# A change to a kernel

A Trainium2 kernel in raw Bass. Each change is traced through the code before it is run; then its result is given, and at the end why.

## The inputs

The reference program's inputs, by name, type and shape:

~~~text
L0_attn_x: float32 [8, 512, 128]
L0_attn_w_q: float32 [128, 1024]
L0_attn_w_kv: float32 [128, 2048]
L0_attn_w_out: float32 [1024, 128]
L0_attn_b_out: float32 [128]
L0_attn_sort_w: float32 [1, 12, 128, 64]
L0_ffn_attn_nw: float32 [128]
L0_ffn_attn_nb: float32 [128]
L0_ffn_wg: float32 [128, 8]
L0_ffn_inter_w: float32 [8, 128, 512]
L0_ffn_inter_b: float32 [8, 512]
L0_ffn_output_w: float32 [8, 512, 128]
L0_ffn_output_b: float32 [8, 128]
L0_ffn_res_inter_w: float32 [128, 512]
L0_ffn_res_inter_b: float32 [512]
L0_ffn_res_output_w: float32 [512, 128]
L0_ffn_res_output_b: float32 [128]
L0_ffn_res_coef: float32 [128, 2]
~~~

## The kernel

This version passes the check below. Parts that the changes do not touch are left out, as marked.

~~~python
from contextlib import ExitStack
import concourse.bass as bass
from concourse import mybir
F32 = mybir.dt.float32
BF16 = mybir.dt.bfloat16
I32 = mybir.dt.int32
ALU = mybir.AluOpType
ACT = mybir.ActivationFunctionType
AX_X = mybir.AxisListType.X
P = 128
TILES = 32
D = 128
DH = 64
HEADS = 16
LOCAL_HEADS = 4
SORT_HEADS = HEADS - LOCAL_HEADS
BUCKETS = 64
W = 8
SEQ = BUCKETS * W
TURNS = 4
TOK = 2 * SEQ
# ... lines 22 to 30 stand in the diff
OUT_OF_SEQUENCE = -1.0e30
def view(t, part, nparts, offset, dims):
    row = t.shape[1]
    return bass.AP(tensor=t, offset=part * row + offset, ap=[[row, nparts]] + dims)
def layer_norm_steps(nc, link, x, stats, small, n, eps, var_ready, wait_root):
    for t in range(n):
        last = nc.vector.bn_stats(stats[:, 6 * t:6 * t + 6], x(t))
    link(last)
    st = stats[:, 0:6 * n].rearrange("p (t s) -> p s t", s=6)
    mean, rstd, a, b, v = (small[:, i * TILES:i * TILES + n] for i in range(5))
    nc.vector.tensor_tensor(a, st[:, 1, :], st[:, 4, :], ALU.add)
    nc.vector.tensor_tensor(b, st[:, 1, :], st[:, 4, :], ALU.subtract)
    link(nc.vector.tensor_tensor(v, st[:, 2, :], st[:, 5, :], ALU.add))
    nc.vector.tensor_scalar(mean, a, 0.5, None, ALU.mult)
    nc.vector.tensor_scalar(v, v, 1.0 / D, eps, ALU.mult, ALU.add)
    link(nc.vector.tensor_tensor(b, b, b, ALU.mult))
    nc.vector.scalar_tensor_tensor(v, b, 0.25, v, ALU.mult, ALU.add).then_inc(var_ready, 1)
    wait_root()
    link(nc.vector.reciprocal(rstd, a))
    link(nc.vector.tensor_tensor(b, rstd, rstd, ALU.mult))
    link(nc.vector.tensor_tensor(b, b, v, ALU.mult))
    link(nc.vector.tensor_scalar(b, b, -0.5, 1.5, ALU.mult, ALU.add))
    link(nc.vector.tensor_tensor(rstd, rstd, b, ALU.mult))
def evacuations():
# ... lines 55 to 65 left out
    for i in range(UNITS + 4):
        if i % 4 == 0 and i < UNITS:
# ... lines 68 to 76 left out
def attention_block(nc, ctx, x_sb, A):
    def sb(name, cols, dt=F32):
        return ctx.enter_context(nc.sbuf_tensor(name, [P, cols], dt))
    def psum(name, cols):
        return ctx.enter_context(nc.psum_tensor(name, [P, cols], F32))
    def sem(name):
        return ctx.enter_context(nc.semaphore(name))
    JOBS, COUNT = evacuations()
    NJOBS = len(JOBS)
    AFTER_PROLOGUE = 1
    w_qkv = sb("w_qkv", 3 * 1024)
    w_out = sb("w_out", 8 * D)
    sort_w = sb("sort_w", SORT_HEADS * BUCKETS)
    bias_out = sb("bias_out", D)
# ... lines 91 to 97 stand in the diff
    k_nat = sb("k_nat", W * 256)
    v_re = sb("v_re", W * 256)
    feats_t = v_re
# ... lines 101 to 117 stand in the diff
    p_wide = sb("p_wide", GROUPS * P)
    stat = sb("stat", 64)
    rstat = sb("rstat", 3 * 16)
    bn = sb("bn", 6 * TILES)
    ln_small = sb("ln_small", 5 * TILES)
    xn_nat = vals[0]
# ... lines 124 to 130 stand in the diff
    consts_ready = sem("consts_ready")
    zeros_ready = sem("zeros_ready")
    pool_chain = sem("pool_chain")
    var_ready = sem("var_ready")
    root_ready = sem("root_ready")
    xn_ready = sem("xn_ready")
    xt_full = sem("xt_full")
    xt_done = sem("xt_done")
    xsum_ready = sem("xsum_ready")
    x_biased = sem("x_biased")
    cur_ready = sem("cur_ready")
    dve_chain = sem("dve_chain")
    r_link = sem("r_link")
    work_full = sem("work_full")
    work_act = sem("work_act")
    work_dve = sem("work_dve")
    r_exped = sem("r_exped")
    r_ready = sem("r_ready")
    own_loaded = sem("own_loaded")
    mixed_loaded = sem("mixed_loaded")
# ... lines 151 to 163 stand in the diff
    e_full = sem("e_full")
    e_done = sem("e_done")
    o_full = sem("o_full")
    o_done = sem("o_done")
    x_flat = x_sb
    xg = x_sb[:, :].rearrange("p (t d) -> p t d", d=D)
    def full(eng, it, name):
        eng.wait_ge(work_full, it * NJOBS + (JOBS[name][0] + 1))
    def emptied(eng, it, name):
        _, who, k = JOBS[name]
        s = work_act if who == "act" else work_dve
        eng.wait_ge(s, it * COUNT[who] + (AFTER_PROLOGUE + k + 1))
    def bank(name, cols=512):
        b = JOBS[name][0] % 2
        return b * 512
# ... lines 179 to 182 left out
    def _(sp):
# ... lines 184 to 188 left out
        sp.dma_start(sort_w[:, :].rearrange("p (h v) -> p h v", h=SORT_HEADS),
# ... lines 190 to 194 left out
        with sp.Fori(0, TURNS) as it:
            for c in range(CHUNKS):
                emptied(sp, it, ("v", c, 3))
                if c == 0:
                    for b in range(2):
                        for g in range(GROUPS):
                            lo = 1 if g == 0 else 0
                            hi = 9 if g == GROUPS - 1 else 10
                            src = BUCKETS * b + GROUPS * g - 1
                            sp.dma_start(view(vals_loc, lo * W, (hi - lo) * W, (b * GROUPS + g) * 256, [[1, 256]]),
                                         view(v_nat, src + lo, hi - lo, 0, [[256, W], [1, 256]])).then_inc(loc_loaded, 16)
                    continue
                dst = vals[(c - 1) % 2]
                for g in range(16):
                    sp.dma_start(view(dst, 0, 64, g * 256, [[1, 256]]),
                                 view(v_nat, 8 * g, 8, 0, [[256, W], [1, 256]])).then_inc(own_loaded, 16)
                emptied(sp, it, ("vr", c, 3))
                for g in range(16):
                    sp.dma_start(view(dst, 64, 64, g * 256, [[1, 256]]),
                                 view(v_re, 8 * g, 8, 0, [[256, W], [1, 256]])).then_inc(mixed_loaded, 16)
    @block.gpsimd
    def _(pool):
        done = [0]
        def link(ins):
            done[0] += 1
            ins.then_inc(pool_chain, 1)
            pool.wait_ge(pool_chain, done[0])
        nc.gpsimd.memset(ident[:, :], 0.0)
        nc.gpsimd.memset(mask_sort[:, :], 1.0)
# ... lines 224 to 241 stand in the diff
                                         base=55, pattern=[[0, W]], channel_multiplier=-1))
        nc.gpsimd.memset(vals_loc[:, :], 0.0).then_inc(zeros_ready, 1)
        pool.wait_ge(zeros_ready, 1)
        nc.gpsimd.memset(stat[:, :], 0.0).then_inc(consts_ready, 1)
        pool.wait_ge(xt_done, 2)
        nc.gpsimd.tensor_copy(xn_cur[:, :], xn_t[:, 0:TOK]).then_inc(cur_ready, 1)
        pool.wait_ge(xn_ready, 8)
        pool.wait_ge(w_loaded, 80)
# ... lines 250 to 258 stand in the diff
            act.wait_ge(var_ready, i + 1)
            nc.scalar.activation(ln_small[:, 2 * TILES:2 * TILES + 16], ln_small[:, 4 * TILES:4 * TILES + 16],
                                 ACT.Sqrt).then_inc(root_ready, 1)
        for n in range(prologue_jobs):
            act.wait_ge(xt_full, n + 1)
            nc.scalar.copy(xn_t[:, n * 512:n * 512 + 512],
                           work[:, (n % 2) * 512:(n % 2) * 512 + 512]).then_inc(xt_done, 1)
        act.sem_inc(work_act, AFTER_PROLOGUE)
        with act.Fori(0, TURNS) as it:
            def empty(name, dst, src):
                full(act, it, name)
                nc.scalar.copy(dst, src).then_inc(work_act, 1)
            def chunk(c):
                for n in range(4):
                    w = bank(("v", c, n))
                    empty(("v", c, n), v_nat[:, n * 512:n * 512 + 512], work[:, w:w + 512])
                for n in range(4):
                    pp, b = divmod(n, 2)
                    w = bank(("k", c, n))
                    if c == 0:
                        o = (pp * 2 + b) * PAD + W
                        empty(("k", c, n), keys_loc[:, o:o + SEQ], work[:, w:w + 512])
                    else:
                        empty(("k", c, n), k_t[:, n * 512:n * 512 + 512], work[:, w:w + 512])
                if c:
                    w = bank(("rt", c))
# ... lines 285 to 291 stand in the diff
                        empty(("kn", c, n), k_nat[:, n * 512:n * 512 + 512], work[:, w:w + 512])
                    act.wait_ge(keys_copied, it * 3 + c)
                    for n in range(4):
                        w = bank(("vr", c, n))
                        empty(("vr", c, n), view(v_re, 0, P, n * 64, [[256, W], [1, 64]]),
                              work[:, w:w + 512].rearrange("p (t d) -> p t d", t=W))
                    for n in range(4):
                        pp, half = divmod(n, 2)
                        w = bank(("kr", c, n))
                        empty(("kr", c, n), view(keys_t, 0, P, pp * 16 * P + 64 + half * 4, [[1, 4], [P, 16], [8, 8]]),
                              work[:, w:w + 512].rearrange("p (t g u) -> p t g u", t=4, g=16))
            for g in range(3):
# ... lines 304 to 328 stand in the diff
                    if u % 4 == 0 and c:
                        full(act, it, ("out", c - 1, 1))
                    act.wait_ge(o_full, it * UNITS + (u + 1))
                    nc.scalar.copy(att_t[:, pp * TOK + b * SEQ:pp * TOK + (b + 1) * SEQ], ps_o[:, :]).then_inc(o_done, 1)
    @block.vector
    def _(dve):
        done = [0]
        def link(ins):
            done[0] += 1
            ins.then_inc(dve_chain, 1)
            dve.wait_ge(dve_chain, done[0])
        for i in range(2):
            dve.wait_ge(x_loaded[i], 16)
            layer_norm_steps(nc, link, lambda t: xg[:, 16 * i + t, :], bn, ln_small, 16, 1e-5,
                             var_ready, lambda: dve.wait_ge(root_ready, i + 1))
            for t in range(16):
                T = 16 * i + t
                ins = nc.vector.tensor_scalar(xn_nat[:, T * D:T * D + D], xg[:, T, :], ln_small[:, t:t + 1],
                                              ln_small[:, TILES + t:TILES + t + 1], ALU.subtract, ALU.mult)
                if t % 4 == 3:
# ... lines 349 to 358 stand in the diff
            rmax, rsum, rinv = (rstat[:, 16 * k:16 * k + SORT_HEADS] for k in range(3))
            lw = [work[:, bank(("logits", g)):bank(("logits", g)) + (8, 4)[g] * 64].rearrange(
                "p (h v) -> p h v", v=BUCKETS) for g in range(2)]
            hs = [(0, 8), (8, 12)]
            R_LINKS = 4
# ... lines 364 to 372 stand in the diff
            rlink(0, nc.vector.tensor_reduce(rmax[:, 8:12], lw[1], AX_X, ALU.max))
            rlink(1, nc.vector.tensor_scalar(rmax, rmax, 0.0, None, ALU.max))
            for g, (a, b) in enumerate(hs):
                nc.vector.scalar_tensor_tensor(
# ... lines 377 to 403 stand in the diff
                        full(dve, it, ("out", c, n))
# ... lines 405 to 433 stand in the diff
                    nc.vector.tensor_reduce(ssum, sv, AX_X, ALU.add).then_inc(sum_done, 1)
                    dve.wait_ge(sum_done, it * UNITS + (u + 1))
                    nc.vector.reciprocal(sinv, ssum).then_inc(inv_done, 1)
                    dve.wait_ge(inv_done, it * UNITS + (u + 1))
# ... lines 438 to 443 stand in the diff
        for n in range(prologue_jobs):
            pe.wait_ge(xn_ready, n + 1)
            if n >= 2:
                pe.wait_ge(xt_done, n - 1)
            for t in range(4):
                T = 4 * n + t
                last = nc.tensor.transpose(work[:, (n % 2) * 512 + t * P:(n % 2) * 512 + t * P + P],
                                           xn_nat[:, T * D:T * D + D], ident[:, :])
            last.then_inc(xt_full, 1)
        pe.wait_ge(xt_done, prologue_jobs)
        pe.wait_ge(w_loaded, 80)
        with pe.Fori(0, TURNS) as it:
            def free_bank(name):
# ... lines 457 to 459 left out
                else:
                    pe.wait_ge(work_dve, it * COUNT["dve"] + AFTER_PROLOGUE)
            def chunk(c):
                if c == 0:
                    pe.wait_ge(cur_ready, it + 1)
                for n in range(4):
                    free_bank(("v", c, n))
                    w = bank(("v", c, n))
                    for h in range(2):
                        last = nc.tensor.matmul(work[:, w + h * 256:w + h * 256 + 256],
                                                view(xn_cur, 0, P, 2 * n + h, [[W, P]]),
                                                w_qkv[:, 2048 + c * 256:2048 + c * 256 + 256], start=True, stop=True)
                    last.then_inc(work_full, 1)
                def project(name, part):
                    for n in range(4):
                        free_bank((name, c, n))
                        w = bank((name, c, n))
                        pp, b = divmod(n, 2)
                        o = part * 1024 + (2 * c + pp) * P
                        nc.tensor.matmul(work[:, w:w + 512], w_qkv[:, o:o + P], xn_cur[:, b * SEQ:(b + 1) * SEQ],
                                         start=True, stop=True).then_inc(work_full, 1)
                project("k", 1)
                if c:
                    if c == 1:
                        pe.wait_ge(r_ready, it * 2 + 2)
                    free_bank(("rt", c))
                    w = bank(("rt", c))
                    for h in range(4):
                        hh = 4 * (c - 1) + h
                        last = nc.tensor.transpose(work[:, w + h * P:w + h * P + P], r_blk[:, hh * P:hh * P + P], ident[:, :])
                    last.then_inc(work_full, 1)
# ... lines 491 to 494 left out
                for n in range(4):
                    free_bank(("kn", c, n))
                    w = bank(("kn", c, n))
                    for t in range(2):
                        for pp in range(2):
                            last = nc.tensor.transpose(work[:, w + t * 256 + pp * P:w + t * 256 + pp * P + P],
                                                       view(k_t, 0, P, pp * TOK + 2 * n + t, [[W, P]]),
                                                       ident[:, :])
                    last.then_inc(work_full, 1)
                emptied(pe, it, ("rt", c))
                for h in range(4):
                    free_bank(("vr", c, h))
                    w = bank(("vr", c, h))
                    nc.tensor.matmul(work[:, w:w + 512], r_t[:, h * P:h * P + P],
                                     view(v_nat, 0, P, h * 64, [[256, W], [1, 64]]),
                                     start=True, stop=True).then_inc(work_full, 1)
                emptied(pe, it, ("kn", c, 3))
                for n in range(4):
                    pp, half = divmod(n, 2)
                    free_bank(("kr", c, n))
                    w = bank(("kr", c, n))
                    for t in range(4):
                        for j in range(2):
                            h = 2 * pp + j
                            o = (4 * half + t) * 256 + h * 64
                            last = nc.tensor.matmul(work[64 * j:64 * j + 64, w + t * P:w + t * P + P],
                                                    k_nat[:, o:o + 64], r_t[:, h * P:h * P + P], start=True, stop=True)
                    last.then_inc(work_full, 1)
            pe.wait_ge(xsum_ready, it + 1)
            for g in range(3):
                free_bank(("feats", g))
                w = bank(("feats", g))
                for h in range(4):
                    for part in range(2):
                        o = part * 1024 + (LOCAL_HEADS + 4 * g + h) * 64
                        last = nc.tensor.matmul(work[64 * part:64 * part + 64, w + h * P:w + h * P + P],
                                                w_qkv[:, o:o + 64], xsum_cur[:, :], start=True, stop=True)
                last.then_inc(work_full, 1)
            for g in range(2):
                free_bank(("logits", g))
                emptied(pe, it, ("feats", 1 + g))
                w = bank(("logits", g))
                for h in range((8, 4)[g]):
                    hh = 8 * g + h
                    last = nc.tensor.matmul(work[:, w + h * 64:w + h * 64 + 64], feats_t[:, hh * P:hh * P + P],
                                            sort_w[:, hh * 64:hh * 64 + 64], start=True, stop=True)
                last.then_inc(work_full, 1)
            for i in range(UNITS + 4):
                if i % 4 == 0 and i < UNITS:
                    chunk(i // 4)
                if i < UNITS:
                    c, pp, b = i // 4, i // 2 % 2, i % 2
                    if i % 4 == 0:
                        emptied(pe, it, ("kr", c, 3) if c else ("q", c, 3))
                        if c:
                            pe.wait_ge(keys_copied, it * 3 + c)
# ... lines 551 to 565 stand in the diff
                    pe.wait_ge(o_done, it * UNITS + (4 * c + 4))
                    for n in range(2):
                        free_bank(("out", c, n))
                        w = bank(("out", c, n))
                        for t in range(4):
                            for pp in range(2):
                                o = pp * TOK + (4 * n + t) * P
                                last = nc.tensor.matmul(work[:, w + t * P:w + t * P + P], att_t[:, o:o + P],
# ... lines 574 to 596 stand in the diff
                if 3 <= i <= UNITS + 2:
                    u = i - 3
                    c, pp, b = u // 4, u // 2 % 2, u % 2
                    if u == 0:
                        pe.wait_ge(loc_loaded, it * 256 + 256)
                    elif u % 4 == 0:
                        pe.wait_ge(own_loaded, it * 768 + 256 * c)
                        pe.wait_ge(mixed_loaded, it * 768 + 256 * c)
                    pe.wait_ge(e_done, it * UNITS + (u + 1))
                    if u:
                        pe.wait_ge(o_done, it * UNITS + u)
                    n = WIN if c == 0 else P
                    v = vals_loc if c == 0 else vals[(c - 1) % 2]
# ... lines 610 to 616 stand in the diff
def feed_forward_block(nc, ctx, x_sb, A, out):
    def sb(name, cols, dt=F32):
        return ctx.enter_context(nc.sbuf_tensor(name, [P, cols], dt))
    def psum(name, cols):
        return ctx.enter_context(nc.psum_tensor(name, [P, cols], F32))
    def sem(name):
        return ctx.enter_context(nc.semaphore(name))
    E = EXPERTS
    CH = INTER // P
    ROW = D + 4
    SLOTS = E * CAP
    TOKENS = TILES * P
    GRP = TOKENS // 512
    VEC = E * CH + CH + 2
# ... lines 631 to 642 left out
    cols = sb("cols", VEC)
    ident = sb("ident_b", P)
    before = sb("before", P, BF16)
# ... lines 646 to 656 left out
    s = {n: sb(n, TILES) for n in ("gmax", "cmax", "gsum", "csum", "top", "first", "slot", "kept", "lost", "share")}
# ... lines 658 to 666 left out
    ps_t = psum("ps_t", 1024)
    ps_h = psum("ps_h", 1024)
    ps_o = psum("ps_o_b", 1024)
    ps_g = psum("ps_g", 512)
    ps_l = psum("ps_l", 512)
# ... lines 672 to 716 left out
    def spread(name, n, off=0):
        return view(s[name], 0, P, off, [[1, TILES], [0, n]])
    block = ctx.enter_context(nc.Block())
    @block.sync
    def _(sp):
# ... lines 722 to 735 left out
        sp.dma_start(moe[0:TOKENS, :].rearrange("(t p) d -> p t d", p=P),
                     view(blank, 0, P, 0, [[ROW, TILES], [1, D]])).then_inc(moe_blank, 16)
        def load_weights(e, i):
            sp.dma_start(w1[i][:, :], A["inter_w"][bass.ds(e, 1), :, :].rearrange("a p n -> (a p) n")).then_inc(we_loaded[i], 16)
            sp.dma_start(w2[i][:, :].rearrange("p (c d) -> p c d", d=D),
                         A["output_w"][bass.ds(e, 1), :, :].rearrange("a (c p) d -> p (a c) d", p=P)).then_inc(we_loaded[i], 16)
        def load_rows(e, i):
            sp.dma_start(xe[i][:, :], disp[bass.ds(e * CAP, CAP), :].rearrange("(p j) r -> p (j r)", p=P)).then_inc(xe_loaded[i], 16)
# ... lines 744 to 748 left out
        with sp.Fori(0, E // 2 - 1) as turn:
# ... lines 750 to 767 left out
    def _(pool):
        done = [0]
        def link(ins):
            done[0] += 1
            ins.then_inc(pool_chain, 1)
            pool.wait_ge(pool_chain, done[0])
# ... lines 774 to 777 left out
        link(nc.gpsimd.memset(ident[:, :], 0.0))
        nc.gpsimd.iota(view(blank, 0, P, D, [[ROW * 4, E], [ROW, 4]]).bitcast(I32),
                       pattern=[[CAP, E], [1, 4]], base=TOKENS, channel_multiplier=4).then_inc(blank_ready, 1)
        nc.gpsimd.iota(view(rows, 0, P, D, [[ROW, TILES]]).bitcast(I32), pattern=[[P, TILES]], base=0,
                       channel_multiplier=1).then_inc(blank_ready, 1)
        nc.gpsimd.affine_select(out=ident[:, :], in_=ident[:, :], compare_op=ALU.not_equal, fill=1.0, base=0,
                                pattern=[[-1, P]], channel_multiplier=1)
        nc.gpsimd.affine_select(out=before[:, :], in_=before[:, :], compare_op=ALU.is_gt, fill=0.0, base=0,
                                pattern=[[1, P]], channel_multiplier=-1)
        nc.gpsimd.iota(slot_i[:, :], pattern=[[P, TILES]], base=SLOTS, channel_multiplier=1)
        nc.gpsimd.iota(counts_i[:, 0:E], pattern=[[-1, E]], base=E, channel_multiplier=0)
        link(nc.gpsimd.iota(counts_i[:, E:2 * E], pattern=[[CAP, E]], base=0, channel_multiplier=0))
# ... lines 790 to 792 left out
        for i in range(4):
            t = TILES // 4
            pool.wait_ge(y_ready, 1)
            nc.gpsimd.tensor_tensor(xg[:, t * i:t * i + t, :], xg[:, t * i:t * i + t, :], yg[:, t * i:t * i + t, :],
                                    ALU.add).then_inc(base_ready, 1)
# ... lines 798 to 800 left out
        for t in range(TILES):
            nc.gpsimd.indirect_dma_start(out=disp[:, :], out_offset=bass.IndirectOffsetOnAxis(ap=slot_i[:, t:t + 1], axis=0),
                                         in_=rows[:, t * ROW:t * ROW + ROW], in_offset=None).then_inc(scattered, 16)
        pool.wait_ge(moe_blank, 16)
        for e in range(E):
            i = e % 2
            pool.wait_ge(o_done, BANKS + GRP + 1 + e)
            for j in range(4):
                nc.gpsimd.indirect_dma_start(
                    out=moe[:, :],
                    out_offset=bass.IndirectOffsetOnAxis(ap=view(xe[i], 0, P, j * ROW + D, [[1, 1]]).bitcast(I32), axis=0),
                    in_=eo[i][:, j * D:j * D + D], in_offset=None).then_inc(sent[i], 16)
    def gelu_steps(act, base, i, bias):
        for c in range(CH):
            act.wait_ge(h_full, base + (c + 1))
# ... lines 816 to 818 left out
    def _(act):
# ... lines 820 to 825 left out
        nc.scalar.copy(cols[:, :], ps_l[:, 0:VEC]).then_inc(vecs_done, 1)
        act.wait_ge(vecs_done, 1)
        for n in range(GRP):
            act.wait_ge(t_full, n + 1)
            nc.scalar.activation(a_t[:, n * 512:n * 512 + 512], ps_t[:, (n % 2) * 512:(n % 2) * 512 + 512], ACT.Identity,
                                 scale=cols[:, c_nw:c_nw + 1], bias=cols[:, c_nb:c_nb + 1]).then_inc(t_done, 1)
        act.wait_ge(shift_ready, 1)
        nc.scalar.activation(gates[:, :], gates[:, :], ACT.Exp).then_inc(exp_ready, 1)
# ... lines 834 to 836 left out
        with act.Fori(0, E // 2) as turn:
            for i in range(2):
                act.wait_ge(xt_full, turn * 2 + (i + 1))
                nc.scalar.activation(xe_t[i][:, :], ps_t[:, i * 512:i * 512 + 512], ACT.Identity,
                                     scale=cols[:, c_nw:c_nw + 1], bias=cols[:, c_nb:c_nb + 1]).then_inc(xt_done, 1)
# ... lines 842 to 844 left out
    def _(dve):
        done = [0]
        def link(ins):
            done[0] += 1
            ins.then_inc(dve_chain, 1)
            dve.wait_ge(dve_chain, done[0])
# ... lines 851 to 853 left out
        for t in range(TILES):
            ins = nc.vector.tensor_scalar(yg[:, t, :], xg[:, t, :], ln_small[:, t:t + 1],
                                          ln_small[:, TILES + t:TILES + t + 1], ALU.subtract, ALU.mult)
        ins.then_inc(y_ready, 1)
# ... lines 858 to 861 left out
        for t in range(TILES):
            nc.vector.tensor_scalar(rg[:, t, 0:D], yg[:, t, :], ln_small[:, t:t + 1],
                                    ln_small[:, TILES + t:TILES + t + 1], ALU.subtract, ALU.mult).then_inc(rows_ready, 1)
# ... lines 865 to 870 left out
        nc.vector.tensor_tensor(gt[:, :, E:E + 2], lg[:, :, E:E + 2], spread("cmax", 2), ALU.subtract).then_inc(shift_ready, 1)
# ... lines 872 to 884 left out
        link(nc.vector.tensor_reduce(s["first"][:, :], w1v, AX_X, ALU.max))
        link(nc.vector.tensor_tensor(chv, w1v, spread("first", E), ALU.is_equal))
# ... lines 887 to 897 left out
        nc.vector.tensor_tensor(slot_i[:, :], s["slot"][:, :], s["lost"][:, :], ALU.add).then_inc(slots_ready, 1)
# ... lines 899 to 903 left out
        with dve.Fori(0, GRP // 2) as turn:
            for i in range(2):
                rv = res[i][:, :].rearrange("p (t d) -> p t d", d=D)
                dve.wait_ge(o_full, turn * 2 + (i + 1))
                nc.vector.tensor_tensor(rv, ps_o[:, i * 512:i * 512 + 512].rearrange("p (t d) -> p t d", d=D),
                                        view(res_b2, 0, P, 0, [[0, 4], [1, D]]), ALU.add).then_inc(o_done, 1)
                dve.wait_ge(o_done, turn * 2 + (BANKS + i + 1))
                c0 = s["csum"][:, bass.ds(turn * 8 + 4 * i, 4)].unsqueeze(2).to_broadcast([P, 4, D])
                nc.vector.tensor_tensor(rv, rv, c0, ALU.mult).then_inc(res_link, 1)
                dve.wait_ge(res_link, turn * 2 + (i + 1))
                xs = x_sb[:, bass.ds(turn * 1024 + 512 * i, 512)]
                nc.vector.tensor_tensor(xs, xs, res[i][:, :], ALU.add).then_inc(res_added, 1)
        with dve.Fori(0, E // 2) as turn:
            for i in range(2):
                dve.wait_ge(o_full, turn * 2 + (GRP + 1 + i))
                be = b2[:, bass.ds(turn * (2 * D) + i * D, D)].unsqueeze(1).to_broadcast([P, 4, D])
                nc.vector.tensor_tensor(eo[i][:, :].rearrange("p (t d) -> p t d", d=D),
                                        ps_o[:, i * 512:i * 512 + 512].rearrange("p (t d) -> p t d", d=D),
                                        be, ALU.add).then_inc(o_done, 1)
        dve.wait_ge(res_added, GRP)
        for i in range(4):
            dve.wait_ge(moe_in[i], 16)
            for t in range(TILES // 4 * i, TILES // 4 * (i + 1)):
                ins = nc.vector.scalar_tensor_tensor(xg[:, t, :], yg[:, t, :], s["share"][:, t:t + 1], xg[:, t, :],
                                                     ALU.mult, ALU.add)
            ins.then_inc(fin, 1)
    @block.tensor
    def _(pe):
        pe.wait_ge(consts_ready, 1)
        pe.wait_ge(weights_in, 64)
        nc.tensor.transpose(ps_l[:, 0:VEC], vecs[0:VEC, :], ident[0:VEC, 0:VEC]).then_inc(vecs_full, 1)
        pe.wait_ge(gate_in, 96)
        for n in range(GRP):
# ... lines 937 to 939 left out
            for t in range(4):
                T = 4 * n + t
                last = nc.tensor.transpose(ps_t[:, (n % 2) * 512 + t * P:(n % 2) * 512 + t * P + P], rg[:, T, 0:D],
                                           ident[:, :])
            last.then_inc(t_full, 1)
        for n in range(GRP):
            pe.wait_ge(t_done, n + 1)
            for T in range(4 * n, 4 * n + 4):
                last = nc.tensor.matmul(ps_g[:, T * (E + 2):(T + 1) * (E + 2)], a_t[:, T * P:T * P + P], w_gate[:, :],
                                        start=True, stop=True)
        last.then_inc(g_full, 1)
        pe.wait_ge(chosen_ready, 1)
        nc.tensor.matmul(ps_l[:, 64:64 + TILES * E], before[:, :], chosen_bf[:, :], start=True, stop=False)
        for k in range(1, TILES):
            last = nc.tensor.matmul(ps_l[:, 64 + k * E:64 + TILES * E], ones[:, :], chosen_bf[:, 0:(TILES - k) * E],
                                    start=False, stop=(k == TILES - 1))
        last.then_inc(l_full, 1)
        def inner(base, wa, moving):
            for c in range(CH):
                pe.wait_ge(h_done, base + (c + 1))
                nc.tensor.matmul(ps_h[:, (c % 2) * 512:(c % 2) * 512 + 512], wa[:, c * P:c * P + P], moving,
                                 start=True, stop=True).then_inc(h_full, 1)
        def outer(base, passes, i, wb):
            pe.wait_ge(h_done, base + (BANKS + CH))
            pe.wait_ge(o_done, passes + 1)
            for j in range(4):
                for c in range(CH):
                    last = nc.tensor.matmul(ps_o[:, i * 512 + j * D:i * 512 + j * D + D],
                                            h_t[i][:, c * 512 + j * P:c * 512 + j * P + P],
                                            wb[:, c * D:c * D + D], start=(c == 0), stop=(c == CH - 1))
            last.then_inc(o_full, 1)
        with pe.Fori(0, GRP // 2) as turn:
            for i in range(2):
                base = turn * (2 * CH) + CH * i
                inner(base, res_w1, a_t[:, bass.ds(turn * 1024 + 512 * i, 512)])
                outer(base, turn * 2 + i, i, res_w2)
        with pe.Fori(0, E // 2) as turn:
            for i in range(2):
                base = turn * (2 * CH) + (GRP * CH + CH * i)
                pe.wait_ge(xe_loaded[i], turn * 16 + 16)
                for j in range(4):
                    last = nc.tensor.transpose(ps_t[:, i * 512 + j * P:i * 512 + j * P + P],
                                               xe[i][:, j * ROW:j * ROW + D], ident[:, :])
                last.then_inc(xt_full, 1)
# ... lines 984 to 990 left out
def program(nc, A, out):
    with ExitStack() as outer:
        x_sb = outer.enter_context(nc.sbuf_tensor("x_sb", [P, TILES * D], F32))
# ... lines 994 to 1013 left out
~~~

## The check

Each version is built for the chip and then run in the instruction-level simulator with its race detector on. The run must end, and the outputs must be finite and agree with the reference within bounds. A version can fail by a data race, a semaphore race, a deadlock, NaN or inf, wrong values, a read of memory that it has not written, or a refusal by the build. The simulator fills memory that was never written with NaN and refuses most reads of bytes that still belong to an earlier tile.

## Change 1, to the kernel above

~~~diff
--- before.py
+++ after.py
@@ -22,9 +22,9 @@
 CHUNKS = 4
 UNITS = 16
 GROUPS = 8
-COMBOS = 2 * GROUPS
 WIN = 10 * W
-PAD = SEQ + 2 * W
+WIDE = 12 * W
+PAD = W + SEQ + 3 * W
 EXPERTS = 8
 CAP = 512
 INTER = 512
@@ -91,7 +91,6 @@
     xn_t = sb("xn_t", TILES * P)
     xn_cur = sb("xn_cur", TOK)
     xsum_cur = sb("xsum_cur", P)
-    r_exp = sb("r_exp", SORT_HEADS * BUCKETS)
     r_blk = sb("r_blk", SORT_HEADS * P)
     r_t = sb("r_t", 4 * P)
     v_nat = sb("v_nat", W * 256)
@@ -101,17 +100,16 @@
     k_t = v_re
     keys_t = sb("keys_t", 2 * 16 * P)
     keys_loc = sb("keys_loc", 4 * PAD)
-    q_t = sb("q_t", 2 * TOK)
+    q_diag = sb("q_diag", 4 * TOK)
     vals = [sb(f"vals{i}", 16 * 256) for i in range(2)]
     vals_loc = sb("vals_loc", 16 * 256)
     att_t = sb("att_t", 2 * TOK)
-    s_masked = [sb(f"s_masked{i}", COMBOS * 64) for i in range(2)]
-    p_t = [sb(f"p_t{i}", COMBOS * 64) for i in range(2)]
+    s_masked = sb("s_masked", GROUPS * P)
+    r_exp = s_masked[:, 0:SORT_HEADS * BUCKETS]
+    p_t = [sb(f"p_t{i}", GROUPS * P) for i in range(2)]
     ident = sb("ident", P)
     mask_sort = sb("mask_sort", 64)
-    mask_loc = sb("mask_loc", 64)
-    pick_sort = sb("pick_sort", 16)
-    pick_loc = sb("pick_loc", 24)
+    mask_loc = sb("mask_loc", WIDE)
     edge = sb("edge", GROUPS * 24)
     shifted = [sb(f"shifted{i}", GROUPS * 24) for i in range(2)]
     probs = [sb(f"probs{i}", GROUPS * 24) for i in range(2)]
@@ -124,7 +122,6 @@
     work = psum("work", 1024)
     ps_s = psum("ps_s", 1024)
     ps_e = psum("ps_e", 1024)
-    ps_c = psum("ps_c", 512)
     ps_o = psum("ps_o", 512)
     x_loaded = [sem(f"x_loaded{i}") for i in range(2)]
     w_loaded = sem("w_loaded")
@@ -151,13 +148,14 @@
     loc_loaded = sem("loc_loaded")
     s_full = sem("s_full")
     s_done = sem("s_done")
-    c_full = sem("c_full")
-    c_done = sem("c_done")
+    picked = sem("picked")
+    shifted_ready = sem("shifted_ready")
     exped = sem("exped")
     keys_copied = sem("keys_copied")
     p_spread = sem("p_spread")
     edge_done = sem("edge_done")
     max_done = sem("max_done")
+    p_t_ready = sem("p_t_ready")
     sum_done = sem("sum_done")
     inv_done = sem("inv_done")
     p_ready = sem("p_ready")
@@ -224,18 +222,23 @@
         nc.gpsimd.memset(mask_loc[:, :], 1.0)
         nc.gpsimd.memset(r_blk[:, :], 0.0)
         nc.gpsimd.memset(keys_loc[:, :], 0.0)
+        nc.gpsimd.memset(q_diag[:, :], 0.0)
         link(nc.gpsimd.memset(edge[:, :], 0.0))
         link(nc.gpsimd.affine_select(out=ident[:, :], in_=ident[:, :], compare_op=ALU.not_equal, fill=1.0,
                                      base=0, pattern=[[-1, P]], channel_multiplier=1))
-        for m, p0, n, reach in ((mask_sort, 0, 64, 7), (mask_sort, 64, 64, 7), (mask_loc, 0, WIN, 23)):
-            v = m[p0:p0 + n, :].rearrange("p (a q) -> p a q", q=W)
+        for p0 in (0, 64):
+            v = mask_sort[p0:p0 + 64, :].rearrange("p (u t) -> p u t", t=W)
             link(nc.gpsimd.affine_select(out=v, in_=v, compare_op=ALU.is_ge, fill=0.0, base=0,
                                          pattern=[[-8, 8], [0, 8]], channel_multiplier=1))
-            link(nc.gpsimd.affine_select(out=v, in_=v, compare_op=ALU.is_ge, fill=0.0, base=reach,
+            link(nc.gpsimd.affine_select(out=v, in_=v, compare_op=ALU.is_ge, fill=0.0, base=7,
                                          pattern=[[8, 8], [0, 8]], channel_multiplier=-1))
-        for h in range(2):
-            first = edge[0:64, h * 4 * 24:h * 4 * 24 + W]
-            last = edge[64:128, (h * 4 + 3) * 24:(h * 4 + 3) * 24 + W]
+            v = mask_loc[p0:p0 + 64, :].rearrange("p (w t) -> p w t", t=W)
+            link(nc.gpsimd.affine_select(out=v, in_=v, compare_op=ALU.is_ge, fill=0.0, base=7,
+                                         pattern=[[8, 12], [0, 8]], channel_multiplier=-1))
+            link(nc.gpsimd.affine_select(out=v, in_=v, compare_op=ALU.is_ge, fill=0.0, base=16,
+                                         pattern=[[-8, 12], [0, 8]], channel_multiplier=1))
+            first = edge[p0:p0 + 64, 0:W]
+            last = edge[p0:p0 + 64, 7 * 24:7 * 24 + W]
             link(nc.gpsimd.affine_select(out=first, in_=first, compare_op=ALU.is_ge, fill=OUT_OF_SEQUENCE,
                                          base=-8, pattern=[[0, W]], channel_multiplier=1))
             link(nc.gpsimd.affine_select(out=last, in_=last, compare_op=ALU.is_ge, fill=OUT_OF_SEQUENCE,
@@ -250,9 +253,23 @@
         for i in range(4):
             xv = xg[:, 8 * i:8 * i + 8, :]
             nc.gpsimd.tensor_tensor(xv, xv, view(bias_out, 0, P, 0, [[0, 8], [1, D]]), ALU.add).then_inc(x_biased, 1)
-        with pool.Fori(0, TURNS - 1) as it:
-            full(pool, it, ("q", 3, 3))
-            nc.gpsimd.tensor_copy(xn_cur[:, :], xn_t[:, bass.ds(it * TOK + TOK, TOK)]).then_inc(cur_ready, 1)
+        with pool.Fori(0, TURNS) as it:
+            for u in range(UNITS):
+                if u == 13:
+                    full(pool, it, ("q", 3, 3))
+                    nxt = (it + 1) % TURNS
+                    nc.gpsimd.tensor_copy(xn_cur[:, :], xn_t[:, bass.ds(nxt * TOK, TOK)]).then_inc(cur_ready, 1)
+                pool.wait_ge(p_ready, it * UNITS + (u + 1))
+                if u:
+                    pool.wait_ge(e_full, it * UNITS + u)
+                if u < 4:
+                    shape, src, m = (GROUPS, 4, 24), [[24, GROUPS], [0, 4], [1, 24]], (mask_loc, [[0, GROUPS], [24, 4], [1, 24]])
+                else:
+                    shape, src, m = (2 * GROUPS, W, W), [[W, 2 * GROUPS], [0, W], [1, W]], (mask_sort, [[0, 2 * GROUPS], [W, W], [1, W]])
+                n = shape[0] * shape[1] * shape[2]
+                nc.gpsimd.tensor_tensor(p_wide[:, 0:n].rearrange("p (a m b) -> p a m b", m=shape[1], b=shape[2]),
+                                        view(probs[u % 2], 0, P, 0, src), view(m[0], 0, P, 0, m[1]),
+                                        ALU.mult).then_inc(p_spread, 1)
     @block.scalar
     def _(act):
         for i in range(2):
@@ -285,7 +302,11 @@
                     empty(("rt", c), r_t[:, :], work[:, w:w + 512])
                 for n in range(4):
                     w = bank(("q", c, n))
-                    empty(("q", c, n), q_t[:, n * 512:n * 512 + 512], work[:, w:w + 512])
+                    full(act, it, ("q", c, n))
+                    for j in range(2):
+                        ins = nc.scalar.copy(view(q_diag, 64 * j, 64, n * 1024 + j * 64, [[P, GROUPS], [1, 64]]),
+                                             work[64 * j:64 * j + 64, w:w + 512].rearrange("p (g q) -> p g q", q=64))
+                    ins.then_inc(work_act, 1)
                 if c:
                     for n in range(4):
                         w = bank(("kn", c, n))
@@ -304,25 +325,21 @@
                 w = bank(("feats", g))
                 empty(("feats", g), feats_t[:, g * 512:g * 512 + 512], work[:, w:w + 512])
             emptied(act, it, ("logits", 1))
-            nc.scalar.activation(r_exp[:, :], r_exp[:, :], ACT.Exp).then_inc(r_exped, 1)
+            nc.scalar.activation(r_exp, r_exp, ACT.Exp).then_inc(r_exped, 1)
             for i in range(UNITS + 3):
                 if i % 4 == 0 and i < UNITS:
                     chunk(i // 4)
-                if 1 <= i <= UNITS:
-                    u = i - 1
+                if i < UNITS:
+                    u = i
                     n = GROUPS * (24 if u < 4 else 16)
-                    act.wait_ge(c_done, it * UNITS + (u + 1))
+                    act.wait_ge(shifted_ready, it * UNITS + (u + 1))
                     nc.scalar.activation(shifted[u % 2][:, 0:n], shifted[u % 2][:, 0:n], ACT.Exp,
                                          scale=1.0 if u < 4 else DH ** -0.5).then_inc(exped, 1)
-                    act.wait_ge(p_ready, it * UNITS + (u + 1))
-                    if u:
-                        act.wait_ge(e_full, it * UNITS + u)
-                    if u < 4:
-                        dims, cols = [[24, GROUPS], [0, 4], [1, 24]], GROUPS * 96
-                    else:
-                        dims, cols = [[W, 2 * GROUPS], [0, W], [1, W]], GROUPS * P
-                    nc.scalar.copy(p_wide[:, 0:cols].rearrange("p (a m b) -> p a m b", m=dims[1][1], b=dims[2][1]),
-                                   view(probs[u % 2], 0, P, 0, dims)).then_inc(p_spread, 1)
+                if i >= 2 and i - 2 < UNITS:
+                    v = i - 2
+                    n = WIDE if v < 4 else P
+                    act.wait_ge(e_full, it * UNITS + (v + 1))
+                    nc.scalar.copy(p_t[v % 2][0:n, :], ps_e[0:n, :]).then_inc(e_done, 1)
                 if i >= 3:
                     u = i - 3
                     c, pp, b = u // 4, u // 2 % 2, u % 2
@@ -349,10 +366,9 @@
                     ins.then_inc(xn_ready, 1)
             dve.wait_ge(xn_ready, 4 * (i + 1))
         dve.wait_ge(consts_ready, 1)
-        nc.vector.tensor_reduce(pick_sort[:, :].rearrange("p (k t) -> p k t", k=2),
-                                ident[:, :].rearrange("p (k u t) -> p k t u", k=2, u=8), AX_X, ALU.add)
-        nc.vector.tensor_reduce(pick_loc[:, :].rearrange("p (r t) -> p r t", r=3),
-                                ident[:, 0:96].rearrange("p (m r t) -> p r t m", m=4, r=3), AX_X, ALU.add)
+        dve.wait_ge(cur_ready, 1)
+        nc.vector.tensor_reduce(xsum_cur[:, :], xn_cur[:, :].rearrange("p (b w) -> p b w", w=W), AX_X,
+                                ALU.add).then_inc(xsum_ready, 1)
         dve.wait_ge(x_biased, 4)
         dve.sem_inc(work_dve, AFTER_PROLOGUE)
         with dve.Fori(0, TURNS) as it:
@@ -364,9 +380,6 @@
             def rlink(k, ins):
                 ins.then_inc(r_link, 1)
                 dve.wait_ge(r_link, it * R_LINKS + (k + 1))
-            dve.wait_ge(cur_ready, it + 1)
-            nc.vector.tensor_reduce(xsum_cur[:, :], xn_cur[:, :].rearrange("p (b w) -> p b w", w=W), AX_X,
-                                    ALU.add).then_inc(xsum_ready, 1)
             full(dve, it, ("logits", 0))
             nc.vector.tensor_reduce(rmax[:, 0:8], lw[0], AX_X, ALU.max)
             full(dve, it, ("logits", 1))
@@ -377,57 +390,31 @@
                     r_exp[:, a * 64:b * 64].rearrange("p (h v) -> p h v", v=BUCKETS), lw[g], 0.0,
                     view(rstat, 0, P, a, [[1, b - a], [0, BUCKETS]]), ALU.max, ALU.subtract).then_inc(work_dve, 1)
             dve.wait_ge(r_exped, it + 1)
-            re3 = r_exp[:, :].rearrange("p (h v) -> p h v", v=BUCKETS)
+            re3 = r_exp.rearrange("p (h v) -> p h v", v=BUCKETS)
             rlink(2, nc.vector.tensor_reduce(rsum, re3, AX_X, ALU.add))
             rlink(3, nc.vector.reciprocal(rinv, rsum))
             for b in range(2):
                 nc.vector.tensor_tensor(
                     view(r_blk, 64 * b, 64, 64 * b, [[P, SORT_HEADS], [1, 64]]),
-                    view(r_exp, 64 * b, 64, 0, [[64, SORT_HEADS], [1, 64]]),
+                    view(s_masked, 64 * b, 64, 0, [[64, SORT_HEADS], [1, 64]]),
                     view(rstat, 64 * b, 64, 32, [[1, SORT_HEADS], [0, 64]]), ALU.mult).then_inc(r_ready, 1)
-            def masked(dst, src, u):
-                n, m = (WIN, mask_loc) if u < 4 else (P, mask_sort)
-                return nc.vector.tensor_tensor(view(dst, 0, n, 0, [[64, COMBOS], [1, 64]]),
-                                               src[0:n, :].rearrange("p (c q) -> p c q", q=64),
-                                               view(m, 0, n, 0, [[0, COMBOS], [1, 64]]), ALU.mult)
             for i in range(UNITS + 4):
                 if i % 4 == 0 and 0 < i < UNITS:
                     emptied(dve, it, ("k", i // 4, 3))
                     nc.vector.tensor_copy(view(keys_t, 0, P, 0, [[P, 32], [1, 64]]),
                                           k_t[:, :].rearrange("p (g k) -> p g k", k=64)).then_inc(keys_copied, 1)
                 if i < UNITS:
+                    width, blocks, m = (WIDE, GROUPS, mask_loc) if i < 4 else (64, 2 * GROUPS, mask_sort)
+                    if i == 0:
+                        dve.wait_ge(r_ready, it * 2 + 2)
                     dve.wait_ge(s_full, it * UNITS + (i + 1))
-                    masked(s_masked[i % 2], ps_s, i).then_inc(s_done, 1)
-                if i >= 7 and (i - 7) % 4 == 0:
-                    c = (i - 7) // 4
-                    for n in range(2):
-                        full(dve, it, ("out", c, n))
-                        w = bank(("out", c, n))
-                        xs = x_flat[:, bass.ds(it * TOK + n * 512, 512)]
-                        nc.vector.tensor_tensor(xs, xs, work[:, w:w + 512], ALU.add).then_inc(work_dve, 1)
-                u = i - 1
-                k = 24 if u < 4 else 16
-                if 0 <= u < UNITS:
-                    col = 256 * (u % 2)
-                    cv = ps_c[:, col:col + GROUPS * k].rearrange("p (g k) -> p g k", k=k)
+                    nc.vector.tensor_tensor(s_masked[:, 0:blocks * width].rearrange("p (a k) -> p a k", k=width),
+                                            view(ps_s, 0, P, 0, [[1024 // blocks, blocks], [1, width]]),
+                                            view(m, 0, P, 0, [[0, blocks], [1, width]]), ALU.mult).then_inc(s_done, 1)
+                if 1 <= i <= UNITS:
+                    u = i - 1
+                    k = 24 if u < 4 else 16
                     sv = shifted[u % 2][:, 0:GROUPS * k].rearrange("p (g k) -> p g k", k=k)
-                    smax = stat[:, 8 * (u % 2):8 * (u % 2) + 8]
-                    dve.wait_ge(c_full, it * UNITS + (u + 1))
-                    src = cv
-                    if u < 4:
-                        nc.vector.tensor_tensor(sv, cv, edge[:, :].rearrange("p (g k) -> p g k", k=k),
-                                                ALU.add).then_inc(edge_done, 1)
-                        dve.wait_ge(edge_done, it * 4 + (u + 1))
-                        src = sv
-                    nc.vector.tensor_reduce(smax, src, AX_X, ALU.max).then_inc(max_done, 1)
-                    dve.wait_ge(max_done, it * UNITS + (u + 1))
-                    nc.vector.tensor_tensor(sv, src, view(stat, 0, P, 8 * (u % 2), [[1, GROUPS], [0, k]]),
-                                            ALU.subtract).then_inc(c_done, 1)
-                if i >= 2 and i - 2 < UNITS:
-                    v = i - 2
-                    dve.wait_ge(e_full, it * UNITS + (v + 1))
-                    masked(p_t[v % 2], ps_e, v).then_inc(e_done, 1)
-                if 0 <= u < UNITS:
                     o = 16 + 8 * (u % 2)
                     ssum, sinv = stat[:, o:o + 8], stat[:, o + 16:o + 24]
                     dve.wait_ge(exped, it * UNITS + (u + 1))
@@ -438,6 +425,35 @@
                     pv = probs[u % 2][:, 0:GROUPS * k].rearrange("p (g k) -> p g k", k=k)
                     nc.vector.tensor_tensor(pv, sv, view(stat, 0, P, o + 16, [[1, GROUPS], [0, k]]),
                                             ALU.mult).then_inc(p_ready, 1)
+                if i < UNITS:
+                    k = 24 if i < 4 else 16
+                    sv = shifted[i % 2][:, 0:GROUPS * k]
+                    sv3 = sv.rearrange("p (g k) -> p g k", k=k)
+                    smax = stat[:, 8 * (i % 2):8 * (i % 2) + 8]
+                    src = s_masked[:, 0:GROUPS * WIDE].rearrange("p (g m k) -> p g k m", g=GROUPS, m=4) if i < 4 else \
+                        s_masked[:, :].rearrange("p (a u t) -> p a t u", u=W, t=W)
+                    dst = sv3 if i < 4 else sv.rearrange("p (a t) -> p a t", t=W)
+                    dve.wait_ge(s_done, it * UNITS + (i + 1))
+                    nc.vector.tensor_reduce(dst, src, AX_X, ALU.add).then_inc(picked, 1)
+                    dve.wait_ge(picked, it * UNITS + (i + 1))
+                    if i < 4:
+                        nc.vector.tensor_tensor(sv, sv, edge[:, :], ALU.add).then_inc(edge_done, 1)
+                        dve.wait_ge(edge_done, it * 4 + (i + 1))
+                    nc.vector.tensor_reduce(smax, sv3, AX_X, ALU.max).then_inc(max_done, 1)
+                    dve.wait_ge(max_done, it * UNITS + (i + 1))
+                    nc.vector.tensor_tensor(sv3, sv3, view(stat, 0, P, 8 * (i % 2), [[1, GROUPS], [0, k]]),
+                                            ALU.subtract).then_inc(shifted_ready, 1)
+                if i == 14:
+                    dve.wait_ge(cur_ready, it + 2)
+                    nc.vector.tensor_reduce(xsum_cur[:, :], xn_cur[:, :].rearrange("p (b w) -> p b w", w=W), AX_X,
+                                            ALU.add).then_inc(xsum_ready, 1)
+                if i >= 7 and (i - 7) % 4 == 0:
+                    c = (i - 7) // 4
+                    for n in range(2):
+                        full(dve, it, ("out", c, n))
+                        w = bank(("out", c, n))
+                        xs = x_flat[:, bass.ds(it * TOK + n * 512, 512)]
+                        nc.vector.tensor_tensor(xs, xs, work[:, w:w + 512], ALU.add).then_inc(work_dve, 1)
     @block.tensor
     def _(pe):
         pe.wait_ge(consts_ready, 1)
@@ -551,15 +567,13 @@
                     if i:
                         pe.wait_ge(s_done, it * UNITS + i)
                     for g in range(GROUPS):
-                        for j in range(2):
-                            if c == 0:
-                                keys = view(keys_loc, 64 * j, 64, (pp * 2 + b) * PAD + g * 64, [[1, WIN]])
-                            else:
-                                keys = view(keys_t, 64 * j, 64, (pp * 16 + b * 8 + g) * P, [[1, P]])
-                            n = WIN if c == 0 else P
-                            o = pp * TOK + b * SEQ + g * 64
-                            last = nc.tensor.matmul(ps_s[0:n, j * 512 + g * 64:j * 512 + g * 64 + 64], keys,
-                                                    q_t[64 * j:64 * j + 64, o:o + 64], start=True, stop=True)
+                        if c == 0:
+                            keys = view(keys_loc, 0, P, (pp * 2 + b) * PAD + g * 64, [[1, WIDE]])
+                        else:
+                            keys = view(keys_t, 0, P, (pp * 16 + b * 8 + g) * P, [[1, P]])
+                        o = (pp * 16 + b * 8 + g) * P
+                        last = nc.tensor.matmul(ps_s[:, g * P:g * P + (P if c else WIDE)], q_diag[:, o:o + P], keys,
+                                                start=True, stop=True)
                     last.then_inc(s_full, 1)
                 if i >= 7 and (i - 7) % 4 == 0:
                     c = (i - 7) // 4
@@ -574,23 +588,12 @@
                                                         w_out[:, (2 * c + pp) * D:(2 * c + pp) * D + D],
                                                         start=(pp == 0), stop=(pp == 1))
                         last.then_inc(work_full, 1)
-                if 1 <= i <= UNITS:
-                    u = i - 1
-                    k, n, pick = (24, WIN, pick_loc) if u < 4 else (16, P, pick_sort)
-                    pe.wait_ge(s_done, it * UNITS + (u + 1))
-                    if u:
-                        pe.wait_ge(c_done, it * UNITS + u)
-                    for g in range(GROUPS):
-                        col = 256 * (u % 2) + g * k
-                        last = nc.tensor.matmul(ps_c[:, col:col + k], s_masked[u % 2][0:n, g * P:g * P + P],
-                                                pick[0:n, :], start=True, stop=True)
-                    last.then_inc(c_full, 1)
                 if 2 <= i <= UNITS + 1:
                     u = i - 2
                     pe.wait_ge(p_spread, it * UNITS + (u + 1))
                     if u:
                         pe.wait_ge(e_done, it * UNITS + u)
-                    n = 96 if u < 4 else P
+                    n = WIDE if u < 4 else P
                     for g in range(GROUPS):
                         last = nc.tensor.transpose(ps_e[0:n, g * P:g * P + P], p_wide[:, g * n:g * n + n], ident[:, :])
                     last.then_inc(e_full, 1)
@@ -610,7 +613,7 @@
                     for g in range(GROUPS):
                         for j in range(2):
                             o = (b * GROUPS + g) * 256 + (2 * pp + j) * 64
-                            q = j * 512 + g * 64
+                            q = g * P + j * 64
                             last = nc.tensor.matmul(ps_o[64 * j:64 * j + 64, g * 64:g * 64 + 64], v[0:n, o:o + 64],
                                                     p_t[u % 2][0:n, q:q + 64], start=True, stop=True)
                     last.then_inc(o_full, 1)
~~~

### Trace

1. The diff in order, without judgement.
 - Constants: `COMBOS` goes; `WIDE = 12 * W` = 96; `PAD` grows from 528 to 8+512+24 = 544.
 - SBUF: `r_exp` becomes a view of the single `s_masked` [128,1024]; `q_diag` (4096 columns) replaces `q_t` (2048); `mask_loc` is 96 wide; the picks go.
 - PSUM: `ps_c` goes. Semaphores: `c_full`/`c_done` go; `picked`, `shifted_ready`, `p_t_ready` arrive.
 - Pool: zeroes `q_diag`, builds new masks and edge, copies `xn_cur` in the loop, writes masked `p_wide`.
 - ScalarE: writes diagonal q, exp at `i = u`, copies `ps_e` to `p_t`.
 - VectorE: `xsum_cur` moves to the prologue and i==14; masks and reduces scores; the softmax tail of u = i-1 precedes the head of i.
 - TensorE: scores have queries on partitions; the pick matmul goes; the transpose takes n = `WIDE`; the output reads columns `g*P+j*64`.

2. Space. SBUF columns change by -768 (`r_exp`) +2048 (`q_diag`) -1024 (one `s_masked`) +32 -40 +4*16 (`keys_loc`) = about +312, or 1.2 KiB. The total can be formed from the printed lines: with `x_sb` it is 53,040 columns, 212,160 bytes a partition. PSUM is `work` 2, `ps_s` 2, `ps_e` 2, `ps_o` 1 = 7 banks.

3. Score shapes. `q_diag[:, o:o+P]` is a 128-column stationary operand with o = (pp*16+b*8+g)*128. The ACT writer uses offset n*1024 + j*64, step P, on partitions 64j, where n = 2pp+b. Both give n*1024+g*128. Head j fills columns j*64, and the other half stays zero from the memset, so the sum over 128 partitions is head j's alone. Output row j*64+q uses columns g*128..+96, and four groups fill one 512-column bank. This matches `edge[p0:p0+64, 0:W]`: group 0 first, group 7 last.

4. Are all keys read written? The local window starts at g*64 and spans 96; g=7 ends at 544 = PAD. Keys sit at W..W+512 and the rest is zero from the memset. Columns 80..95 belong to later keys, and `mask_loc` must kill them. Its view is w 0..11, t 0..7: `7 - p + 8w >= 0` and `16 + p - 8w >= 0` on local p. With p = 8a+q, this keeps w in a..a+2, whose maximum is 9. So only the 80 real keys count.

5. Local pick: "p (g m k) -> p g k m" with m=4, k=24. Column = 24m+k with w=3m+(k//8). Three consecutive w's map to three distinct k residues, each summed once: slot r = w mod 3. The edge for query bucket 0 (p<8) marks k 0..7, i.e. w=0, the preceding bucket; base -8 fills p<8. The last line's base is hidden but unchanged context; p≥56 has a=7, w=7,8,9, and w=9 mod 3 = 0, k 0..7, as written. This closes.

6. Spreading: for u<4, shape (8,4,24), source [24,8],[0,4],[1,24], mask [0,8],[24,4],[1,24]: n=768, stride 96 per group. TensorE transposes `p_wide[:, g*96:...]` into `ps_e[0:96, g*128:..]`. For sorted units the shape is (16,8,8): mask [0,16],[8,8],[1,8] covers 64 columns; source [8,16],[0,8],[1,8] reads probs of 16 per group. The sorted pick is "p (a u t) -> p a t u" with a=16, u=t=8, destination a*8+t. Consistent. All Pool operands are SBUF.

7. Output: `p_t[0:n, g*128+j*64]` holds keys by head-j queries. For c=0, n = `WIN` = 80 of 96 rows, which suffices. `vals_loc` rows 0..79 match.

8. `s_masked` aliasing with `r_exp`: in a turn, VectorE writes `r_exp` for the logits, ACT exponentiates in place, VectorE reads it for `r_blk`, and unit 0 writes `s_masked` after `r_ready` reaches it*2+2. Is the next turn's `r_exp` write behind the last reduce of unit 15? The same queue waits `picked` after that reduce. Ordered.

9. Single `s_masked` between units: the unit i mask write follows the unit i-1 reduce, whose `picked` VectorE waited for. The read of `s_masked` waits `s_done`. Closed.

10. `p_wide` on Pool: u overwrites it after `e_full >= it*16+u`, i.e. transpose u-1 complete. For u = 0 nothing waits for the previous turn's unit 15 explicitly. Pool waits `p_ready` it*16+1. VectorE reaches unit 0 of the next turn only after its iteration i=19, which waits `full("out",3,n)`; TensorE issues those after `o_done` 16, which follows `e_done` 16, which follows `e_full` 16. Closed transitively.

11. `probs[u%2]`: VectorE writes unit u's probs at i=u+1. Who ensures that Pool has read unit u-2? The removed path had `e_full` waits on VectorE (v=i-2: `e_full` v+1 = i-1 before writing probs for i-1). Now VectorE waits `exped` u+1 before that write. ACT issues exp u at i=u; before it, at i=u-1, ACT waited `e_full` it*16+(u-3+1) = unit u-3 only. So exp u implies `e_full` of unit u-3, not `p_spread` of u-2. Other routes: `s_full` of unit i=u+1 on VectorE at iteration u+1. TensorE issues scores i at its iteration i; before that, at iteration i-1 = u, it waited `p_spread` for unit u-2. So `s_full` of unit u+1 follows `p_spread` u-1 (as iteration u runs units `u = i-2` = u-2: count u-1). That wait stands before issuing scores of u+1 in program order. The mask at i=u+1 waits `s_full` u+2 ahead of the probs write. For u=15, i=16 has no scores: does anything show Pool finished unit 13? Iteration 16's VectorE waits `exped` 16 only; the last `s_full` is 16, from TensorE iteration 15, after iteration 14's wait on `p_spread` 13, i.e. unit 12. At i=15 VectorE also waits `full("out",2,n)` ((15-7)%4==0), placed last in iteration 15. TensorE issues those in its iteration 15, after iteration 14's `p_spread` 13 and before iteration 15's wait for unit 13. It waits `o_done` 12, unit 11.

12. So the write of `probs[1]` for unit 15 at i=16 against Pool's read of `probs[1]` for unit 13. ACT's route: exp 15 at i=15 follows ACT's iteration 14, which waits `e_full` 13 (v=12) and `o_full` 12 (u=11). Only unit 12's transpose. Pool's unit 13 begins with `full("q",3,3)` and a 1024-column `xn_cur` copy, then waits `e_full` it*16+13 before the spread. i=14 on VectorE waits `cur_ready` it+2, set by that copy, which precedes the unit-13 spread on Pool. So `cur_ready` does not cover the spread.

13. Any further edge from `p_spread` 14? Its only waiter is TensorE, iteration 15, after `out` 2. Afterwards come `e_full` 14, `e_done`, `o_full` and later. VectorE waits between i=15 and the probs 15 write: `s_full` 16 (TensorE iteration 15, before the wait), `s_done`, `exped` 15, `sum_done`, `inv_done`, `picked`, `max_done`, `out` 2, then `exped` 16, `sum_done`, `inv_done`. ACT exp 15 needs `shifted_ready` 16. None carries unit 13's spread. Pool also cannot be bounded by `p_ready`, which is its input.

14. Does a hidden line supply it? The printed VectorE hunk of i=16 is contiguous from `exped` through `p_ready`, and ACT's from exp 14 to exp 15 shows its waits except an `own_loaded`-like part; the hidden chunk only applies at i%4==0, so not at 15. TensorE chunk(3) comes at iteration 12. So the write/read pair on `probs[1]` in every turn is unordered by semaphores.

15. `shifted[u%2]`: written at i by reduce, previously read by the probs write of i-2 on VectorE, issued an iteration earlier with no wait on it, `p_ready` unwaited. However VectorE later waits `picked`, for an instruction behind it on an in-order engine; ACT's exp follows. That `picked` wait orders this same-engine write-after-read.

16. `xn_cur`: after `q` 3,3 filled, all projections of the turn are done, and `xsum_cur` feats reads are long past. `xsum_ready` it+1 is prologue 1 plus one per turn; `cur_ready` it+2 likewise. The fourth turn's extra copy is of `xn_t[0]`. Closed.

17. Ranking: values, shapes and PSUM banks hold, and no cycle showed. The fault met is the unordered overwrite of `probs[1]` by unit 15 against Pool's read for unit 13. It is a matter of ordering, so the race detector should report it whatever the timing. The forecast is a data race; the residual doubt is a transitive edge missed.

Verdict before the run: it fails with a data race (chance of passing: 22 in 100).

### Result

The version failed with a data race.

~~~text
RaceCondition: Single-core race (core 0)
WRITE(probs1) without proper synchronization with prior op READ(probs1) which is Pool instruction #47, but this WRITE is only synchronized with Pool instructions through #46.
Prior Instruction I-350 :  PL TensorTensor wait:S[e_full]>=R[Pool_tmp_325] out=[dt.float32@p_wide_set:[[1024, 128], [1, 1024]]] in=[dt.float32@probs1_set:[[192, 128], [8, 16], [0, 8], [1, 8]], dt.float32@mask_sort_set:[[64, 128], [0, 16], [1, 64]]] op=AluOpType.mult  update:S[p_spread]++1
Current Instruction I-1407 : DVE TensorTensor wait:S[inv_done]>=R[DVE_tmp_1378] out=[dt.float32@probs1_set:[[192, 128], [1, 128]]] in=[dt.float32@shifted1_set:[[192, 128], [1, 128]], dt.float32@stat_set+40:[[64, 128], [1, 8], [0, 16]]] op=AluOpType.mult  update:S[p_ready]++1
~~~

## Trying a fix

Steps 11 to 14 found it. Pool #47 is unit 13's `p_wide` product reading `probs1`; #46 is the `xn_cur` copy before it, covered by `cur_ready`. I-1407 is the `p_ready` write for unit 15. That write needs a `p_spread` wait through unit `u - 2`.

~~~diff
--- before.py
+++ after.py
@@ -423,4 +423,6 @@
                     nc.vector.reciprocal(sinv, ssum).then_inc(inv_done, 1)
                     dve.wait_ge(inv_done, it * UNITS + (u + 1))
+                    if u >= 2:
+                        dve.wait_ge(p_spread, it * UNITS + (u - 1))
                     pv = probs[u % 2][:, 0:GROUPS * k].rearrange("p (g k) -> p g k", k=k)
                     nc.vector.tensor_tensor(pv, sv, view(stat, 0, P, o + 16, [[1, GROUPS], [0, k]]),
~~~

Count `it * UNITS + (u - 1)` includes unit `u - 2`, so each slot is read before it is rewritten; units 0 and 1 are covered by the last `out` jobs. Pool's next `p_spread` follows the counted one through `e_full`. No cycle appears: unit 13's spread needs `p_ready` 14 and `e_full` 13, both reached before VectorE's iteration 16. The doubt is another race that this first one hid. Chance of passing: 85 in 100.

The patched version passed the check.

The pass confirms that ordering VectorE's rewrite behind Pool's read removes the reported race and that no other fault shows; it was not run on a chip. The patch cures the fault. For units 2 to 14 the wait is already implied by `s_full`, so new order comes only at unit 15. "Pool #47 is unit 13's" rests on code order; the message names no unit.

## Why change 1 failed

The rule, supported by the Trainium skill's page "Trainium Architecture — The Big Picture" (engines synchronise only through semaphores), is that a buffer's reuse must be ordered after another engine's last read of the old contents. Before the change, ScalarE spread the probs itself, and VectorE waited for `e_full` of the preceding unit before rewriting a slot, at unit 15 too. A chip supplies no such order: a late Pool read could take unit 15's values.

The trace in hindsight. Steps 11 to 14 decided it, and they hold on the cause. The near-miss in step 12, a `cur_ready` that reaches the copy but not the spread behind it, is the instructive one.

False words. Step 5: "The last line's base is hidden"; the kernel listing prints it, `base=55`, which gives the p≥56 that the step uses. Step 11: "Iteration 16's VectorE waits `exped` 16 only"; it also waits its own `sum_done` 16 and `inv_done` 16, which order nothing on Pool. Step 14: "except an `own_loaded`-like part"; ScalarE's loop lines are all printed there, its `chunk` included, and `own_loaded` is waited on by TensorE.

To carry over. When the read of a double-buffered tile moves to another engine, recheck that every reuse by the writer is ordered after that read. Include the last units of the loop, where an order that came only from the next unit's waits no longer occurs.
